# A change to a kernel

A Trainium2 kernel in raw Bass. Each change is traced through the code before it is run; then its result is given, and at the end why.

## The inputs

From the reference program:

~~~python
kernel_name = 'mk_adaln_d1_jaxref_r8_2f5bc7'
~~~

The reference program's inputs, by name, type and shape:

~~~text
L0_attn_x: float32 [16, 256, 128]
L0_attn_W_DQ: float32 [128, 32]
L0_attn_W_UQ: float32 [32, 128]
L0_attn_W_QR: float32 [32, 64]
L0_attn_W_DKV: float32 [128, 32]
L0_attn_W_UK: float32 [32, 128]
L0_attn_W_UV: float32 [32, 128]
L0_attn_W_KR: float32 [128, 4]
L0_attn_W_O: float32 [128, 128]
L0_ffn_norm_weight: float32 [128]
L0_ffn_router_weight: float32 [8, 128]
L0_ffn_gate_up_weight: float32 [8, 704, 128]
L0_ffn_down_weight: float32 [8, 128, 352]
L0_ffn_residual_alpha: float32 []
L0_c: float32 [16, 128]
L0_wmod: float32 [128, 768]
~~~

## The kernel

This version passes the check below. Parts that the changes do not touch are left out, as marked.

~~~python
import math
import numpy as np
import concourse.bass as bass
from concourse import mybir
from contextlib import ExitStack
B, S, D = 16, 256, 128
P = 128
T = S // P
H, DH, DR, DL = 16, 8, 4, 32
DQK = DH + DR
E, HID = 8, 352
HW = 3 * P
NT = B * T
NTOK = B * S
LN_EPS, RMS_EPS = 1e-5, 1e-6
SC = 1.0 / math.sqrt(DQK)
E_HI = float(np.exp(np.float32(80.0) * np.float32(SC)))
E_LO = float(np.exp(np.float32(-80.0) * np.float32(SC)))
HG = 8
QR = HG * DQK
NG = H // HG
COMBOS = [(0, 0), (0, 1), (1, 0), (0, 2), (2, 0), (1, 1)]
NC = len(COMBOS)
STAGES = (-2, -1, 0, 1, 2, 3)
KST = 96
NPAIR = H // 2
VW = 32
QBLK = NTOK // P + 1
QROWS = QBLK * P
DUMMY = E * QBLK
NBLK = (2 * NTOK) // P + E - 1
PAYW = D + 2
PADID = 1 << 20
C_ID, C_UT, C_ONE, C_MASK, C_TRIG, C_SIGN = 0, 128, 256, 384, 512, 1024
C_IOTA = C_SIGN + NG * QR
C_BASE0 = C_IOTA + E
C_ID0 = C_BASE0 + E
C_BLK = C_ID0 + 4
C_PAD = C_BLK + NBLK
CW = C_PAD + PAYW
W_A, W_B, W_QA, W_QB, W_K, W_V, W_O, W_R = 0, 128, 256, 448, 640, 832, 960, 1088
W_NW, W_AL, W_CT, WW = 1096, 1097, 1098, 1114
def adaln_kernel(nc, x, consts, wsmall, wmod, gup, down, out):
    fp32, bf16 = mybir.dt.float32, mybir.dt.bfloat16
    i32, u32 = mybir.dt.int32, mybir.dt.uint32
    ALU, ACT, AX = mybir.AluOpType, mybir.ActivationFunctionType, mybir.AxisListType
    queue = nc.dram_tensor("queue", [(DUMMY + 1) * P, PAYW], fp32).ap()
    ydram = nc.dram_tensor("ydram", [2 * NTOK, D], fp32).ap()
    qdram = nc.dram_tensor("qdram", [2, 3, QR, NG * S], bf16).ap()
    kdram = nc.dram_tensor("kdram", [2, 3, QR, NG * S], bf16).ap()
    modrow = nc.dram_tensor("modrow", [B, 5 * D], fp32).ap()
    ctx = ExitStack()
    with ctx:
        def sb(name, shape, dt=fp32):
            return ctx.enter_context(nc.sbuf_tensor(name, shape, dt))
        def sem(name):
            return ctx.enter_context(nc.semaphore(name))
        cst = sb("cst", [P, CW])
        ws = sb("ws", [P, WW])
        wm = sb("wm", [P, 6 * D])
        xall = sb("xall", [P, NT * D])
        gu = sb("gu", [P, E * 2 * HID])
        dn = sb("dn", [P, E * 3 * D])
# ... lines 64 to 68 left out
        rstd1 = sb("rstd1", [P, NT])
        shift1 = sb("shift1", [P, NT])
        tmp1 = sb("tmp1", [P, 2, NT])
        mhalf = sb("mhalf", [P, NT])
        epst = sb("epst", [P, 2 * T])
# ... lines 74 to 80 left out
        bc = sb("bc", [P, 2, 4 * D])
# ... lines 82 to 84 left out
        qs = sb("qs", [QR, 3, NG * S], bf16)
        ks = sb("ks", [QR, 3, NG * S], bf16)
        rq = sb("rq", [QR, NG * S])
        rk = sb("rk", [QR, NG * S])
        stq = sb("stq", [P, 2, H, S], bf16)
        stk = sb("stk", [P, 2, H, S], bf16)
        va = sb("va", [P, 2, T, H * VW])
        pt = sb("pt", [P, NPAIR, 2, 2 * S])
        ot = sb("ot", [P, 4, S])
        rden = sb("rden", [P, T, H])
        at = sb("at", [P, T, H * DH])
        aTs = sb("aTs", [P, S])
        wog = sb("wog", [P, D])
        st2 = sb("st2", [P, T, 6])
        mv2 = sb("mv2", [P, T, 2])
        ve2 = sb("ve2", [P, T])
        rstd2 = sb("rstd2", [P, T])
        t1 = sb("t1", [P, T, D])
        h2 = sb("h2", [P, T, D])
        gbh = sb("gbh", [P, T, D])
        h2Ts = sb("h2Ts", [P, S])
        sqj = sb("sqj", [P, D])
        ss = sb("ss", [P, T])
        ve3 = sb("ve3", [P, T])
        rstd3 = sb("rstd3", [P, T])
        pl = sb("pl", [P, 2, T, 2, PAYW])
# ... lines 111 to 123 left out
        dest = sb("dest", [P, 2, T * 2], u32)
        idf = sb("idf", [P, T * 2])
        SCB = [ctx.enter_context(nc.psum_tensor(f"SC{n}", [P, 2, 512], fp32)) for n in range(2)]
        OB, FA, FB, BK = (ctx.enter_context(nc.psum_tensor(n, [P, 512], fp32)) for n in ("OB", "FA", "FB", "BK"))
        ident = cst[:, C_ID:C_ID + P]
# ... lines 129 to 140 left out
        bc_in, scat = [s["bc_in0"], s["bc_in1"]], [s["scat0"], s["scat1"]]
        DMA = 16
        def need(eng, sm, value):
            if isinstance(value, int) and value <= 0:
                return
            eng.wait_ge(sm, value)
        def apart(eng):
            eng.wait_ge(s["cst_in"], DMA)
        def schedule(eng, emit):
            def stages(i):
                return [0 <= i - behind < B for behind in STAGES]
            for i in range(-2, 4):
                emit((0, i), *stages(i))
            with eng.Fori(2, 7) as j:
                emit((j, 0), *stages(4))
                emit((j, 1), *stages(5))
            for i in range(14, B + 3):
                emit((0, i), *stages(i))
        def batches(i):
            return [(i[0], i[1] - behind) for behind in STAGES]
        def num(b):
            return 2 * b[0] + b[1]
        def par(b):
            return b[1] % 2
        def half(b):
            return b[0] + b[1] // 2
        def xtile(b, t=0, n=T):
            if isinstance(b[0], int):
                return slice((num(b) * T + t) * D, (num(b) * T + t + n) * D)
            return bass.ds(b[0] * (2 * T * D) + (b[1] * T + t) * D, n * D)
        def col(b, n=1):
            if isinstance(b[0], int):
                return slice(num(b) * n, num(b) * n + n)
            return bass.ds(b[0] * (2 * n) + b[1] * n, n)
        first = ExitStack()
        block = first.enter_context(nc.Block())
        @block.sync
        def _(sp):
            xv = x.rearrange("b (t p) d -> p (b t) d", p=P)
            xs = xall[:, :].rearrange("p (n d) -> p n d", d=D)
            sp.dma_start(ws[:, :], wsmall).then_inc(s["ws_in"], DMA)
            sp.dma_start(wm[:, :], wmod).then_inc(s["wm_in"], DMA)
            for n in range(4):
                sp.dma_start(xs[:, 8 * n:8 * n + 8, :], xv[:, 8 * n:8 * n + 8, :]).then_inc(s["x_in"], DMA)
            sp.dma_start(cst[:, :], consts).then_inc(s["cst_in"], DMA)
            sp.dma_start(gu[:, :], gup).then_inc(s["w_in"], DMA)
            sp.dma_start(dn[:, :], down).then_inc(s["w_in"], DMA)
            sp.wait_ge(s["mrow_ready"], 1)
            sp.dma_start(modrow, mrow[:, :]).then_inc(s["modrow_out"], DMA)
            sp.wait_ge(s["cst_in"], DMA)
            sp.dma_start(queue[DUMMY * P:(DUMMY + 1) * P, :], cst[:, C_PAD:C_PAD + PAYW]).then_inc(s["dummy_out"], DMA)
            sp.wait_ge(s["modrow_out"], DMA)
            sp.wait_ge(s["z_stack"], 4)
            def load_bc(a):
                need(sp, s["base_ready"], num(a) - 1)
                src = modrow[col(a), 0:4 * D].to_broadcast([P, 4 * D])
                sp.dma_start(bc[:, par(a), :], src).then_inc(bc_in[par(a)], DMA)
            def part_out(parts, dram, arrived, ready, written, f):
                apart(sp)
                for r in ready:
                    need(sp, s[r], num(f) + 1)
                need(sp, s["pv_done"], 4 * num(f) - 7)
                sp.dma_start(dram[par(f)].rearrange("s q n -> q s n"), parts[:, :, :]).then_inc(s[written], DMA)
            def stack(dram, dst, arrived, written, side, f):
                need(sp, s[written], DMA * num(f) + DMA)
                need(sp, s["sc_done"], NPAIR * num(f) - NPAIR)
                for n, combo in enumerate(COMBOS):
                    sp.dma_start(dst[n * DQK:(n + 1) * DQK, par(f), :, :],
                                 dram[par(f), combo[side]].rearrange("(r h) (g n) -> r (h g) n", h=HG, g=NG))\
                      .then_inc(arrived[par(f)], DMA)
            def emit(i, front, vproj, attn, back, norm, route):
                f, v, a, r, u, q = batches(i)
                if front:
                    part_out(qs, qdram, stq_in, ("q1_ready", "q2_ready", "q3_ready"), "q_out", f)
                    part_out(ks, kdram, stk_in, ("k1_ready", "k2_ready", "k3_ready"), "k_out", f)
                if attn:
                    load_bc(a)
                if front:
                    stack(qdram, stq, stq_in, "q_out", 0, f)
                    stack(kdram, stk, stk_in, "k_out", 1, f)
            schedule(sp, emit)
        @block.tensor
        def _(pe):
# ... lines 224 to 236 left out
            def scores(a, p):
                if p == 0:
                    need(pe, stq_in[par(a)], (half(a) + 1) * (DMA * NC))
                    need(pe, stk_in[par(a)], (half(a) + 1) * (DMA * NC))
                need(pe, s["exp_done"], NPAIR * num(a) + (p - 1))
                for hh in range(2):
                    h = 2 * p + hh
                    dst = SCB[p % 2][:, hh, :]
                    mm(dst[:, 0:S], stk[0:KST, par(a), h, 0:P], stq[0:KST, par(a), h, 0:S], start=True, stop=True)
                    last = mm(dst[:, S:S + P], stk[0:KST, par(a), h, P:S], stq[0:KST, par(a), h, P:S],
                              start=True, stop=True)
                last.then_inc(s["sc_done"], 1)
# ... lines 249 to 261 left out
            def emit(i, front, vproj, attn, back, norm, route):
# ... lines 263 to 267 left out
                if route:
# ... lines 269 to 273 left out
                    R = FB[:, 0:3 * E]
# ... lines 275 to 370 left out
        @block.scalar
# ... lines 372 to 377 left out
            def exps(a, p):
                need(act, s["sc_done"], NPAIR * num(a) + (p + 1))
                need(act, s["pv_done"], 4 * num(a) + (p // 2 - 3))
                af(pt[:, p, :, 0:S + P], SCB[p % 2][:, :, 0:S + P], ACT.Exp, scale=SC)\
                    .then_inc(s["exp_done"], 1)
            def copy_out(a, hf):
                need(act, s["pv_done"], 4 * num(a) + (2 * hf + 2))
                need(act, s["ot_done"], num(a))
                af(ot[:, 2 * hf:2 * hf + 2, :].rearrange("p g n -> p (g n)"), OB[:, :], ACT.Copy)\
                    .then_inc(s["o_ready"], 1)
# ... lines 388 to 467 left out
        @block.vector
        def _(dve):
            V = nc.vector
# ... lines 471 to 522 left out
            def clip(a, p):
                need(dve, s["exp_done"], NPAIR * num(a) + (p + 1))
                diag = pt[:, p, :, :].rearrange("p h (n c) -> p (h n) c", c=2 * P)[:, :, 0:P]
                stt(out=diag, in0=diag, scalar=E_LO, in1=mask4[:, :, :], op0=ALU.max, op1=ALU.min)
                off = pt[:, p, :, P:2 * P]
                ts(off, off, E_LO, E_HI, ALU.max, ALU.min).then_inc(s["clip_done"], 1)
# ... lines 529 to 674 left out
        @block.gpsimd
        def _(pool):
            G = nc.gpsimd
            for st in (stq, stk):
                for par_ in range(2):
                    G.memset(st[64:KST, par_, :, :], 0.0).then_inc(s["z_stack"], 1)
            pool.wait_ge(s["z_stack"], 4)
            G.memset(epst[:, 0:T], LN_EPS)
            G.memset(epst[:, T:2 * T], RMS_EPS)
            G.memset(mhalf[:, :], -0.5).then_inc(s["z_half"], 1)
            G.memset(va[:, :, :, :], 1.0).then_inc(s["z_va"], 1)
            pool.wait_ge(s["z_half"], 1)
            pool.wait_ge(s["mv1_ready"], 1)
            G.tensor_tensor(rstd1[:, :], tmp1[:, 1, :], mhalf[:, :], ALU.pow).then_inc(s["rstd1_ready"], 1)
            def emit(i, front, vproj, attn, back, norm, route):
                f, v, a, r, u, q = batches(i)
                if norm:
                    need(pool, s["ss_ready"], 2 * num(u) + 2)
                    G.tensor_tensor(ve3[:, :], ss[:, :], epst[:, T:2 * T], ALU.add)\
                        .then_inc(s["ve3_ready"], 1)
                    need(pool, s["ve3_ready"], num(u) + 1)
                    need(pool, s["lg_ready"], num(u))
                    need(pool, s["pl_ready"], num(u))
                    G.tensor_tensor(rstd3[:, :], ve3[:, :], mhalf[:, 0:T], ALU.pow).then_inc(s["rstd3_ready"], 1)
                    for t in range(T):
                        last = G.tensor_tensor(gbh[:, t, :], h2[:, t, :], bc[:, par(u), 3 * D:4 * D], ALU.mult)
                    last.then_inc(s["gbh_ready"], 1)
                    need(pool, s["gbh_ready"], num(u) + 1)
                    G.tensor_tensor(xall[:, xtile(u)], xall[:, xtile(u)], gbh[:, :, :].rearrange("p t d -> p (t d)"),
                                    ALU.add).then_inc(s["base_ready"], 1)
                if back:
                    need(pool, bc_in[par(r)], (half(r) + 1) * DMA)
                    need(pool, s["wo_done"], num(r))
                    G.tensor_tensor(wog[:, :], ws[:, W_O:W_O + D], bc[:, par(r), 0:D], ALU.mult)\
                        .then_inc(s["wog_ready"], 1)
                if route:
                    apart(pool)
                    need(pool, s["dest_ready"], num(q) + 1)
                    need(pool, s["pl_ready"], num(q) + 1)
                    for t in range(T):
                        for k in range(2):
                            G.indirect_dma_start(
                                queue, bass.IndirectOffsetOnAxis(dest[:, par(q), 2 * t + k:2 * t + k + 1], 0),
                                pl[:, par(q), t, k, :], None).then_inc(scat[par(q)], DMA)
                if front:
                    need(pool, s["k2_ready"], num(f) + 1)
                    G.tensor_tensor(ks[:, 2, :], rk[:, :], ks[:, 1, :], ALU.subtract).then_inc(s["k3_ready"], 1)
                    need(pool, s["q2_ready"], num(f) + 1)
                    G.tensor_tensor(qs[:, 2, :], rq[:, :], qs[:, 1, :], ALU.subtract).then_inc(s["q3_ready"], 1)
                if back:
                    need(pool, s["mv2_ready"], num(r) + 1)
                    G.tensor_tensor(ve2[:, :], mv2[:, :, 1], epst[:, 0:T], ALU.add).then_inc(s["ve2_ready"], 1)
                    need(pool, s["ve2_ready"], num(r) + 1)
                    need(pool, s["h2_ready"], num(r))
                    G.tensor_tensor(rstd2[:, :], ve2[:, :], mhalf[:, 0:T], ALU.pow).then_inc(s["rstd2_ready"], 1)
            schedule(pool, emit)
        first.close()
        block = ctx.enter_context(nc.Block())
        NE1 = E - 1
        XBUF = 8
        UNR2 = XBUF
        M0, M1 = 2, (NBLK - 2) // UNR2
        cnt = sb("cnt", [P, E])
        cnti = sb("cnti", [P, E], i32)
        nbf = sb("nbf", [P, E])
        bend = sb("bend", [P, E])
        padi = sb("padi", [1, E], i32)
        wrow = sb("wrow", [P, E])
        ge = sb("ge", [1, NBLK, E])
        gw = sb("gw", [1, NBLK, NE1])
        bf_ = sb("bf_", [1, 3, NBLK])
        bi = sb("bi", [1, 2, NBLK], i32)
        xb = sb("xb", [P, XBUF, PAYW])
        xTs = sb("xTs", [P, 2, P])
        sg = sb("sg", [P, 2, HID])
        hid = sb("hid", [P, 2, HW])
        hTs = sb("hTs", [P, 2, HW])
        ysb = sb("ysb", [P, XBUF, D])
        gba = pt[:, 0:2, :, :].rearrange("p s h c -> p (s h c)").rearrange("p (b d) -> p b d", d=D)
        NCH = 8
        TCH = NT // NCH
        ybuf = [st[:, :, :, :].rearrange("p a h n -> p (a h n)").bitcast(fp32) for st in (stq, stk)]
        GUB, HB, XP, YP = SCB, (OB, FA), FB, BK
        names2 = """table_step table_ready pad_ready padded gu_ready gba_in xt_done xts_ready gu_done
            sg_ready hid_ready z_hid ht_done hts_ready y_done y_ready yin0 yin1 yin2 yin3 yin4 yin5 yin6 yin7
            sum1 sum2 sum3 out_done""".split()
        s.update({n: sem(n) for n in names2})
        xb_in = [sem(f"xb_in{n}") for n in range(XBUF)]
        yscat = [sem(f"yscat{n}") for n in range(XBUF)]
        def nb_(k):
            return UNR2 * k[0] + k[1]
        def slot(k):
            return k[1] % XBUF
        def uses(k):
            return k[0] + k[1] // XBUF
        def at_block(k):
            return slice(nb_(k), nb_(k) + 1) if isinstance(k[0], int) else bass.ds(k[0] * UNR2 + k[1], 1)
        def block_steps(eng, step):
            step((0, -2), True, False, False, False)
            step((0, -1), True, True, False, False)
            step((0, 0), True, True, True, False)
            for n in range(1, M0 * UNR2):
                step((0, n), True, True, True, True)
            with eng.Fori(M0, M1) as m:
                for n in range(UNR2):
                    step((m, n), True, True, True, True)
            for n in range(M1 * UNR2, NBLK - 2):
                step((0, n), True, True, True, True)
            step((0, NBLK - 2), False, True, True, True)
            step((0, NBLK - 1), False, False, True, True)
            step((0, NBLK), False, False, False, True)
        def plus(k, n):
            return (k[0], k[1] + n)
        @block.sync
        def _(sp):
            sp.wait_ge(s["pad_ready"], 1)
            for e in range(E):
                row = sp.value_load(padi[0:1, e:e + 1], min_val=0, max_val=DUMMY * P - P)
                sp.dma_start(queue[bass.ds(row, P), :], cst[:, C_PAD:C_PAD + PAYW]).then_inc(s["padded"], DMA)
            sp.wait_ge(scat[0], B // 2 * 4 * DMA)
            sp.wait_ge(scat[1], B // 2 * 4 * DMA)
            sp.wait_ge(s["dummy_out"], DMA)
            sp.wait_ge(s["padded"], E * DMA)
            sp.wait_ge(s["table_ready"], 1)
            def load(b):
                apart(sp)
                need(sp, yscat[slot(b)], uses(b) * DMA)
                row = sp.value_load(bi[0:1, 1, at_block(b)], min_val=0, max_val=DUMMY * P)
                sp.dma_start(xb[:, slot(b), :], queue[bass.ds(row, P), :]).then_inc(xb_in[slot(b)], DMA)
            for n in range(UNR2):
                load((0, n))
            gb_rows = modrow[:, 4 * D:5 * D].rearrange("(o b) d -> o b d", o=1)
            sp.dma_start(gba[:, :, :], gb_rows.to_broadcast([P, B, D])).then_inc(s["gba_in"], DMA)
            with sp.Fori(1, M1) as m:
                for n in range(UNR2):
                    load((m, n))
            for n in range(M1 * UNR2, NBLK):
                load((0, n))
            for n in range(XBUF):
                sp.wait_ge(yscat[n], (NBLK - n + XBUF - 1) // XBUF * DMA)
            yv = ydram.rearrange("(k n p) d -> p k n d", p=P, k=2)
            ov = out.rearrange("b (t p) d -> p (b t) d", p=P)
            for n in range(NCH):
                for k in range(2):
                    sp.dma_start(ybuf[k][:, n * TCH * D:(n + 1) * TCH * D].rearrange("p (t d) -> p t d", d=D),
                                 yv[:, k, n * TCH:(n + 1) * TCH, :]).then_inc(s[f"yin{n}"], DMA)
            for n in range(NCH):
                sp.wait_ge(s["sum3"], n + 1)
                sp.dma_start(ov[:, n * TCH:(n + 1) * TCH, :],
                             xall[:, n * TCH * D:(n + 1) * TCH * D].rearrange("p (t d) -> p t d", d=D))\
                  .then_inc(s["out_done"], DMA)
            sp.wait_ge(s["out_done"], NCH * DMA)
        @block.tensor
        def _(pe):
            mm = nc.tensor.matmul
            pe.wait_ge(s["table_ready"], 1)
            pe.wait_ge(s["gu_ready"], 1)
            pe.wait_ge(s["z_hid"], 1)
            REGS, LOADED = 8, 4
            experts = [pe.alloc_register(f"expert{n}") for n in range(REGS)]
            def load_experts(k):
                n = LOADED if not isinstance(k[0], int) else min(LOADED, NBLK - nb_(k))
                if n <= 0:
                    return
                at = slice(nb_(k), nb_(k) + n) if isinstance(k[0], int) else bass.ds(k[0] * UNR2 + k[1], n)
                pe.reg_load([experts[(k[1] + c) % REGS] for c in range(n)], bi[0:1, 0, at])
            def expert(b):
                return nc.snap(experts[b[1] % REGS]).with_bounds(min_val=0, max_val=E - 1)
            load_experts((0, 0))
            load_experts((0, LOADED - 3))
            def step(k, x, g, h, d):
                if g:
                    b = plus(k, 1)
                    need(pe, s["xts_ready"], nb_(b) + 1)
                    need(pe, s["hid_ready"], nb_(b) - 1)
                    e = expert(b)
                    for n in range(2):
                        last = mm(GUB[b[1] % 2][:, n, 0:HID], xTs[:, b[1] % 2, :],
                                  gu[:, bass.ds(e * (2 * HID) + n * HID, HID)], start=True, stop=True)
                    last.then_inc(s["gu_done"], 1)
                if x:
                    b = plus(k, 2)
                    need(pe, xb_in[slot(b)], (uses(b) + 1) * DMA)
                    need(pe, s["xts_ready"], nb_(b))
                    nc.tensor.transpose(XP[:, 0:P], xb[:, slot(b), 0:D], ident).then_inc(s["xt_done"], 1)
                if d:
                    b = plus(k, -1)
                    need(pe, s["hts_ready"], nb_(b) + 1)
                    need(pe, s["y_ready"], nb_(b))
                    e = expert(b)
                    for n in range(3):
                        last = mm(YP[:, 0:D], hTs[:, b[1] % 2, n * P:(n + 1) * P],
                                  dn[:, bass.ds(e * (3 * D) + n * D, D)], start=(n == 0), stop=(n == 2))
                    last.then_inc(s["y_done"], 1)
                if k[1] % LOADED == LOADED - 1 and k[1] > 0:
                    load_experts(plus(k, 2))
                if h:
                    need(pe, s["hid_ready"], nb_(k) + 1)
                    need(pe, s["hts_ready"], nb_(k) - 1)
                    for n in range(3):
                        last = nc.tensor.transpose(HB[k[1] % 2][:, n * P:(n + 1) * P],
                                                   hid[:, k[1] % 2, n * P:(n + 1) * P], ident)
                    last.then_inc(s["ht_done"], 1)
            block_steps(pe, step)
        @block.scalar
        def _(act):
            af = nc.scalar.activation
            act.wait_ge(s["w_in"], 2 * DMA)
            af(gu[:, :], gu[:, :], ACT.Copy, scale=ws[:, W_NW:W_NW + 1]).then_inc(s["gu_ready"], 1)
            def step(k, x, g, h, d):
                if g:
                    b = plus(k, 1)
                    need(act, s["gu_done"], nb_(b) + 1)
                    need(act, s["hid_ready"], nb_(b) - 1)
                    af(sg[:, b[1] % 2, :], GUB[b[1] % 2][:, 0, 0:HID], ACT.Silu).then_inc(s["sg_ready"], 1)
                if h:
                    need(act, s["ht_done"], nb_(k) + 1)
                    need(act, s["y_done"], nb_(k) - 1)
                    af(hTs[:, k[1] % 2, :], HB[k[1] % 2][:, 0:HW], ACT.Copy).then_inc(s["hts_ready"], 1)
            block_steps(act, step)
        @block.vector
        def _(dve):
            V = nc.vector
            tt, ts, stt, cp = V.tensor_tensor, V.tensor_scalar, V.scalar_tensor_tensor, V.tensor_copy
            steps = [0]
            def chain(ins):
                steps[0] += 1
                ins.then_inc(s["table_step"], 1)
                dve.wait_ge(s["table_step"], steps[0])
# ... lines 904 to 911 left out
            J = cst[0:1, C_BLK:C_BLK + NBLK]
# ... lines 913 to 926 left out
            def step(k, x, g, h, d):
                if x:
                    b = plus(k, 2)
                    need(dve, s["xt_done"], nb_(b) + 1)
                    need(dve, s["gu_done"], nb_(b) - 1)
                    cp(xTs[:, b[1] % 2, :], XP[:, 0:P]).then_inc(s["xts_ready"], 1)
                if g:
                    b = plus(k, 1)
                    need(dve, s["sg_ready"], nb_(b) + 1)
                    need(dve, s["ht_done"], nb_(b) - 1)
                    tt(hid[:, b[1] % 2, 0:HID], sg[:, b[1] % 2, :], GUB[b[1] % 2][:, 1, 0:HID], ALU.mult)\
                        .then_inc(s["hid_ready"], 1)
                if d:
                    b = plus(k, -1)
                    need(dve, s["y_done"], nb_(b) + 1)
                    need(dve, yscat[slot(b)], uses(b) * DMA)
                    ts(ysb[:, slot(b), :], YP[:, 0:D], xb[:, slot(b), D:D + 1], None, ALU.mult)\
                        .then_inc(s["y_ready"], 1)
# ... lines 945 to 957 left out
        def _(pool):
            G = nc.gpsimd
            below = G.to_reg(2 * NTOK - 2)
            bound = pool.alloc_register("bound")
            def step(k, x, g, h, d):
                if not d:
                    return
                b = plus(k, -1)
                need(pool, s["y_ready"], nb_(b) + 1)
                pool.reg_add(bound, below, 1)
                G.indirect_dma_start(ydram, bass.IndirectOffsetOnAxis(xb[:, slot(b), D + 1:D + 2].bitcast(u32), 0),
                                     ysb[:, slot(b), :], None, bounds_check=bound, oob_is_err=False)\
                 .then_inc(yscat[slot(b)], DMA)
            block_steps(pool, step)
            for n in range(NCH):
                pool.wait_ge(s["sum2"], n + 1)
                c0, c1 = n * TCH * D, (n + 1) * TCH * D
                G.tensor_tensor(xall[:, c0:c1], xall[:, c0:c1], ybuf[0][:, c0:c1], ALU.add).then_inc(s["sum3"], 1)
# ... lines 976 to 985 left out
    for n, row in enumerate((cos[0], sin[0], cos[1], sin[1])):
# ... lines 987 to 1039 left out
    dn = np.zeros((E, 3 * P, D), np.float32)
    dn[:, 0:HID, :] = a["L0_ffn_down_weight"].transpose(0, 2, 1)
    dn = np.ascontiguousarray(dn.reshape(E, 3, P, D).transpose(2, 0, 1, 3).reshape(P, E * 3 * D))
    return w, gup, dn
def kernel(**inputs):
# ... lines 1045 to 1047 left out
    w, gup, dn = host_layout(a)
# ... lines 1049 to 1051 left out
    args = [nc.dram_tensor(n, v.shape, mybir.dt.float32, kind="ExternalInput").ap() for n, v in arrays.items()]
    out = nc.dram_tensor("out", (B, S, D), mybir.dt.float32, kind="ExternalOutput").ap()
# ... lines 1054 to 1057 left out
~~~

## The check

Each version is built for the chip and then run in the instruction-level simulator with its race detector on. The run must end, and the outputs must be finite and agree with the reference within bounds. A version can fail by a data race, a semaphore race, a deadlock, NaN or inf, wrong values, a read of memory that it has not written, or a refusal by the build. The simulator fills memory that was never written with NaN and refuses most reads of bytes that still belong to an earlier tile.

## Change 1, to the kernel above

~~~diff
--- before.py
+++ after.py
@@ -172,8 +172,62 @@
             if isinstance(b[0], int):
                 return slice(num(b) * n, num(b) * n + n)
             return bass.ds(b[0] * (2 * n) + b[1] * n, n)
-        first = ExitStack()
-        block = first.enter_context(nc.Block())
+        NE1 = E - 1
+        XBUF = 8
+        UNR2 = XBUF
+        M0, M1 = 2, (NBLK - 2) // UNR2
+        cnt = sb("cnt", [P, E])
+        cnti = sb("cnti", [P, E], i32)
+        nbf = sb("nbf", [P, E])
+        bend = sb("bend", [P, E])
+        padi = sb("padi", [1, E], i32)
+        wrow = sb("wrow", [P, E])
+        ge = sb("ge", [1, NBLK, E])
+        gw = sb("gw", [1, NBLK, NE1])
+        bf_ = sb("bf_", [1, 3, NBLK])
+        bi = sb("bi", [1, 2, NBLK], i32)
+        xb = sb("xb", [P, XBUF, PAYW])
+        xTs = sb("xTs", [P, 2, P])
+        sg = sb("sg", [P, 2, HID])
+        hid = sb("hid", [P, 2, HW])
+        hTs = sb("hTs", [P, 2, HW])
+        ysb = sb("ysb", [P, XBUF, D])
+        gba = pt[:, 0:2, :, :].rearrange("p s h c -> p (s h c)").rearrange("p (b d) -> p b d", d=D)
+        NCH = 8
+        TCH = NT // NCH
+        ybuf = [st[:, :, :, :].rearrange("p a h n -> p (a h n)").bitcast(fp32) for st in (stq, stk)]
+        GUB, HB, XP, YP = SCB, (OB, FA), FB, BK
+        names2 = """table_step table_ready pad_ready padded gu_ready gba_in xt_done xts_ready gu_done
+            sg_ready hid_ready z_hid ht_done hts_ready y_done y_ready yin0 yin1 yin2 yin3 yin4 yin5 yin6 yin7
+            sum1 sum2 sum3 out_done""".split()
+        s.update({n: sem(n) for n in names2})
+        xb_in = [sem(f"xb_in{n}") for n in range(XBUF)]
+        yscat = [sem(f"yscat{n}") for n in range(XBUF)]
+        def nb_(k):
+            return UNR2 * k[0] + k[1]
+        def slot(k):
+            return k[1] % XBUF
+        def uses(k):
+            return k[0] + k[1] // XBUF
+        def at_block(k):
+            return slice(nb_(k), nb_(k) + 1) if isinstance(k[0], int) else bass.ds(k[0] * UNR2 + k[1], 1)
+        def block_steps(eng, step):
+            step((0, -2), True, False, False, False)
+            step((0, -1), True, True, False, False)
+            step((0, 0), True, True, True, False)
+            for n in range(1, M0 * UNR2):
+                step((0, n), True, True, True, True)
+            with eng.Fori(M0, M1) as m:
+                for n in range(UNR2):
+                    step((m, n), True, True, True, True)
+            for n in range(M1 * UNR2, NBLK - 2):
+                step((0, n), True, True, True, True)
+            step((0, NBLK - 2), False, True, True, True)
+            step((0, NBLK - 1), False, False, True, True)
+            step((0, NBLK), False, False, False, True)
+        def plus(k, n):
+            return (k[0], k[1] + n)
+        block = ctx.enter_context(nc.Block())
         @block.sync
         def _(sp):
             xv = x.rearrange("b (t p) d -> p (b t) d", p=P)
@@ -219,6 +273,47 @@
                     stack(qdram, stq, stq_in, "q_out", 0, f)
                     stack(kdram, stk, stk_in, "k_out", 1, f)
             schedule(sp, emit)
+            sp.wait_ge(s["pad_ready"], 1)
+            _, rows = nc.values_load_multi_w_load_instructions(
+                padi[0:1, :], engines=[mybir.EngineType.SP], min_val=0, max_val=DUMMY * P - P)
+            for row in rows:
+                sp.dma_start(queue[bass.ds(row, P), :], cst[:, C_PAD:C_PAD + PAYW]).then_inc(s["padded"], DMA)
+            sp.wait_ge(scat[0], B // 2 * 4 * DMA)
+            sp.wait_ge(scat[1], B // 2 * 4 * DMA)
+            sp.wait_ge(s["dummy_out"], DMA)
+            sp.wait_ge(s["padded"], E * DMA)
+            sp.wait_ge(s["table_ready"], 1)
+            def load(k, count):
+                first = nb_(k)
+                at = slice(first, first + count) if isinstance(k[0], int) else bass.ds(k[0] * UNR2, count)
+                apart(sp)
+                _, rows = nc.values_load_multi_w_load_instructions(
+                    bi[0:1, 1, at], engines=[mybir.EngineType.SP], min_val=0, max_val=DUMMY * P)
+                for n, row in enumerate(rows):
+                    b = plus(k, n)
+                    need(sp, yscat[slot(b)], uses(b) * DMA)
+                    sp.dma_start(xb[:, slot(b), :], queue[bass.ds(row, P), :]).then_inc(xb_in[slot(b)], DMA)
+            load((0, 0), UNR2)
+            sp.wait_ge(s["pv_done"], 4 * B)
+            gb_rows = modrow[:, 4 * D:5 * D].rearrange("(o b) d -> o b d", o=1)
+            sp.dma_start(gba[:, :, :], gb_rows.to_broadcast([P, B, D])).then_inc(s["gba_in"], DMA)
+            with sp.Fori(1, M1) as m:
+                load((m, 0), UNR2)
+            load((M1, 0), NBLK - M1 * UNR2)
+            for n in range(XBUF):
+                sp.wait_ge(yscat[n], (NBLK - n + XBUF - 1) // XBUF * DMA)
+            yv = ydram.rearrange("(k n p) d -> p k n d", p=P, k=2)
+            ov = out.rearrange("b (t p) d -> p (b t) d", p=P)
+            for n in range(NCH):
+                for k in range(2):
+                    sp.dma_start(ybuf[k][:, n * TCH * D:(n + 1) * TCH * D].rearrange("p (t d) -> p t d", d=D),
+                                 yv[:, k, n * TCH:(n + 1) * TCH, :]).then_inc(s[f"yin{n}"], DMA)
+            for n in range(NCH):
+                sp.wait_ge(s["sum3"], n + 1)
+                sp.dma_start(ov[:, n * TCH:(n + 1) * TCH, :],
+                             xall[:, n * TCH * D:(n + 1) * TCH * D].rearrange("p (t d) -> p t d", d=D))\
+                  .then_inc(s["out_done"], DMA)
+            sp.wait_ge(s["out_done"], NCH * DMA)
         @block.tensor
         def _(pe):
             mm = nc.tensor.matmul
@@ -368,6 +463,61 @@
                                   ws[:, W_V:W_V + P], start=True, stop=True)
                     last.then_inc(s["v_done"], 1)
             schedule(pe, emit)
+            mm = nc.tensor.matmul
+            pe.wait_ge(s["table_ready"], 1)
+            pe.wait_ge(s["gu_ready"], 1)
+            pe.wait_ge(s["exp_done"], NPAIR * B)
+            pe.wait_ge(s["o_ready"], 2 * B)
+            pe.wait_ge(s["rk_ready"], B)
+            pe.wait_ge(s["bank_free"], B)
+            pe.wait_ge(s["lg_ready"], B)
+            pe.wait_ge(s["z_hid"], 1)
+            REGS, LOADED = 8, 4
+            experts = [pe.alloc_register(f"expert{n}") for n in range(REGS)]
+            def load_experts(k):
+                n = LOADED if not isinstance(k[0], int) else min(LOADED, NBLK - nb_(k))
+                if n <= 0:
+                    return
+                at = slice(nb_(k), nb_(k) + n) if isinstance(k[0], int) else bass.ds(k[0] * UNR2 + k[1], n)
+                pe.reg_load([experts[(k[1] + c) % REGS] for c in range(n)], bi[0:1, 0, at])
+            def expert(b):
+                return nc.snap(experts[b[1] % REGS]).with_bounds(min_val=0, max_val=E - 1)
+            load_experts((0, 0))
+            load_experts((0, LOADED - 3))
+            def step(k, x, g, h, d):
+                if g:
+                    b = plus(k, 1)
+                    need(pe, s["xts_ready"], nb_(b) + 1)
+                    need(pe, s["hid_ready"], nb_(b) - 1)
+                    e = expert(b)
+                    for n in range(2):
+                        last = mm(GUB[b[1] % 2][:, n, 0:HID], xTs[:, b[1] % 2, :],
+                                  gu[:, bass.ds(e * (2 * HID) + n * HID, HID)], start=True, stop=True)
+                    last.then_inc(s["gu_done"], 1)
+                if x:
+                    b = plus(k, 2)
+                    need(pe, xb_in[slot(b)], (uses(b) + 1) * DMA)
+                    need(pe, s["xts_ready"], nb_(b))
+                    nc.tensor.transpose(XP[:, 0:P], xb[:, slot(b), 0:D], ident).then_inc(s["xt_done"], 1)
+                if d:
+                    b = plus(k, -1)
+                    need(pe, s["hts_ready"], nb_(b) + 1)
+                    need(pe, s["y_ready"], nb_(b))
+                    e = expert(b)
+                    for n in range(3):
+                        last = mm(YP[:, 0:D], hTs[:, b[1] % 2, n * P:(n + 1) * P],
+                                  dn[:, bass.ds(e * (3 * D) + n * D, D)], start=(n == 0), stop=(n == 2))
+                    last.then_inc(s["y_done"], 1)
+                if k[1] % LOADED == LOADED - 1 and k[1] > 0:
+                    load_experts(plus(k, 2))
+                if h:
+                    need(pe, s["hid_ready"], nb_(k) + 1)
+                    need(pe, s["hts_ready"], nb_(k) - 1)
+                    for n in range(3):
+                        last = nc.tensor.transpose(HB[k[1] % 2][:, n * P:(n + 1) * P],
+                                                   hid[:, k[1] % 2, n * P:(n + 1) * P], ident)
+                    last.then_inc(s["ht_done"], 1)
+            block_steps(pe, step)
         @block.scalar
         def _(act):
             af = nc.scalar.activation
@@ -465,6 +615,20 @@
                     af(va[:, par(v), :, :].rearrange("p t (h v) -> p (t h) v", v=VW)[:, :, 0:DH],
                        FB[:, 0:S].rearrange("p (n v) -> p n v", v=DH), ACT.Copy).then_inc(s["v_ready"], 1)
             schedule(act, emit)
+            af = nc.scalar.activation
+            act.wait_ge(s["w_in"], 2 * DMA)
+            af(gu[:, :], gu[:, :], ACT.Copy, scale=ws[:, W_NW:W_NW + 1]).then_inc(s["gu_ready"], 1)
+            def step(k, x, g, h, d):
+                if g:
+                    b = plus(k, 1)
+                    need(act, s["gu_done"], nb_(b) + 1)
+                    need(act, s["hid_ready"], nb_(b) - 1)
+                    af(sg[:, b[1] % 2, :], GUB[b[1] % 2][:, 0, 0:HID], ACT.Silu).then_inc(s["sg_ready"], 1)
+                if h:
+                    need(act, s["ht_done"], nb_(k) + 1)
+                    need(act, s["y_done"], nb_(k) - 1)
+                    af(hTs[:, k[1] % 2, :], HB[k[1] % 2][:, 0:HW], ACT.Copy).then_inc(s["hts_ready"], 1)
+            block_steps(act, step)
         @block.vector
         def _(dve):
             V = nc.vector
@@ -672,228 +836,6 @@
                 if attn:
                     clip(a, 7)
             schedule(dve, emit)
-        @block.gpsimd
-        def _(pool):
-            G = nc.gpsimd
-            for st in (stq, stk):
-                for par_ in range(2):
-                    G.memset(st[64:KST, par_, :, :], 0.0).then_inc(s["z_stack"], 1)
-            pool.wait_ge(s["z_stack"], 4)
-            G.memset(epst[:, 0:T], LN_EPS)
-            G.memset(epst[:, T:2 * T], RMS_EPS)
-            G.memset(mhalf[:, :], -0.5).then_inc(s["z_half"], 1)
-            G.memset(va[:, :, :, :], 1.0).then_inc(s["z_va"], 1)
-            pool.wait_ge(s["z_half"], 1)
-            pool.wait_ge(s["mv1_ready"], 1)
-            G.tensor_tensor(rstd1[:, :], tmp1[:, 1, :], mhalf[:, :], ALU.pow).then_inc(s["rstd1_ready"], 1)
-            def emit(i, front, vproj, attn, back, norm, route):
-                f, v, a, r, u, q = batches(i)
-                if norm:
-                    need(pool, s["ss_ready"], 2 * num(u) + 2)
-                    G.tensor_tensor(ve3[:, :], ss[:, :], epst[:, T:2 * T], ALU.add)\
-                        .then_inc(s["ve3_ready"], 1)
-                    need(pool, s["ve3_ready"], num(u) + 1)
-                    need(pool, s["lg_ready"], num(u))
-                    need(pool, s["pl_ready"], num(u))
-                    G.tensor_tensor(rstd3[:, :], ve3[:, :], mhalf[:, 0:T], ALU.pow).then_inc(s["rstd3_ready"], 1)
-                    for t in range(T):
-                        last = G.tensor_tensor(gbh[:, t, :], h2[:, t, :], bc[:, par(u), 3 * D:4 * D], ALU.mult)
-                    last.then_inc(s["gbh_ready"], 1)
-                    need(pool, s["gbh_ready"], num(u) + 1)
-                    G.tensor_tensor(xall[:, xtile(u)], xall[:, xtile(u)], gbh[:, :, :].rearrange("p t d -> p (t d)"),
-                                    ALU.add).then_inc(s["base_ready"], 1)
-                if back:
-                    need(pool, bc_in[par(r)], (half(r) + 1) * DMA)
-                    need(pool, s["wo_done"], num(r))
-                    G.tensor_tensor(wog[:, :], ws[:, W_O:W_O + D], bc[:, par(r), 0:D], ALU.mult)\
-                        .then_inc(s["wog_ready"], 1)
-                if route:
-                    apart(pool)
-                    need(pool, s["dest_ready"], num(q) + 1)
-                    need(pool, s["pl_ready"], num(q) + 1)
-                    for t in range(T):
-                        for k in range(2):
-                            G.indirect_dma_start(
-                                queue, bass.IndirectOffsetOnAxis(dest[:, par(q), 2 * t + k:2 * t + k + 1], 0),
-                                pl[:, par(q), t, k, :], None).then_inc(scat[par(q)], DMA)
-                if front:
-                    need(pool, s["k2_ready"], num(f) + 1)
-                    G.tensor_tensor(ks[:, 2, :], rk[:, :], ks[:, 1, :], ALU.subtract).then_inc(s["k3_ready"], 1)
-                    need(pool, s["q2_ready"], num(f) + 1)
-                    G.tensor_tensor(qs[:, 2, :], rq[:, :], qs[:, 1, :], ALU.subtract).then_inc(s["q3_ready"], 1)
-                if back:
-                    need(pool, s["mv2_ready"], num(r) + 1)
-                    G.tensor_tensor(ve2[:, :], mv2[:, :, 1], epst[:, 0:T], ALU.add).then_inc(s["ve2_ready"], 1)
-                    need(pool, s["ve2_ready"], num(r) + 1)
-                    need(pool, s["h2_ready"], num(r))
-                    G.tensor_tensor(rstd2[:, :], ve2[:, :], mhalf[:, 0:T], ALU.pow).then_inc(s["rstd2_ready"], 1)
-            schedule(pool, emit)
-        first.close()
-        block = ctx.enter_context(nc.Block())
-        NE1 = E - 1
-        XBUF = 8
-        UNR2 = XBUF
-        M0, M1 = 2, (NBLK - 2) // UNR2
-        cnt = sb("cnt", [P, E])
-        cnti = sb("cnti", [P, E], i32)
-        nbf = sb("nbf", [P, E])
-        bend = sb("bend", [P, E])
-        padi = sb("padi", [1, E], i32)
-        wrow = sb("wrow", [P, E])
-        ge = sb("ge", [1, NBLK, E])
-        gw = sb("gw", [1, NBLK, NE1])
-        bf_ = sb("bf_", [1, 3, NBLK])
-        bi = sb("bi", [1, 2, NBLK], i32)
-        xb = sb("xb", [P, XBUF, PAYW])
-        xTs = sb("xTs", [P, 2, P])
-        sg = sb("sg", [P, 2, HID])
-        hid = sb("hid", [P, 2, HW])
-        hTs = sb("hTs", [P, 2, HW])
-        ysb = sb("ysb", [P, XBUF, D])
-        gba = pt[:, 0:2, :, :].rearrange("p s h c -> p (s h c)").rearrange("p (b d) -> p b d", d=D)
-        NCH = 8
-        TCH = NT // NCH
-        ybuf = [st[:, :, :, :].rearrange("p a h n -> p (a h n)").bitcast(fp32) for st in (stq, stk)]
-        GUB, HB, XP, YP = SCB, (OB, FA), FB, BK
-        names2 = """table_step table_ready pad_ready padded gu_ready gba_in xt_done xts_ready gu_done
-            sg_ready hid_ready z_hid ht_done hts_ready y_done y_ready yin0 yin1 yin2 yin3 yin4 yin5 yin6 yin7
-            sum1 sum2 sum3 out_done""".split()
-        s.update({n: sem(n) for n in names2})
-        xb_in = [sem(f"xb_in{n}") for n in range(XBUF)]
-        yscat = [sem(f"yscat{n}") for n in range(XBUF)]
-        def nb_(k):
-            return UNR2 * k[0] + k[1]
-        def slot(k):
-            return k[1] % XBUF
-        def uses(k):
-            return k[0] + k[1] // XBUF
-        def at_block(k):
-            return slice(nb_(k), nb_(k) + 1) if isinstance(k[0], int) else bass.ds(k[0] * UNR2 + k[1], 1)
-        def block_steps(eng, step):
-            step((0, -2), True, False, False, False)
-            step((0, -1), True, True, False, False)
-            step((0, 0), True, True, True, False)
-            for n in range(1, M0 * UNR2):
-                step((0, n), True, True, True, True)
-            with eng.Fori(M0, M1) as m:
-                for n in range(UNR2):
-                    step((m, n), True, True, True, True)
-            for n in range(M1 * UNR2, NBLK - 2):
-                step((0, n), True, True, True, True)
-            step((0, NBLK - 2), False, True, True, True)
-            step((0, NBLK - 1), False, False, True, True)
-            step((0, NBLK), False, False, False, True)
-        def plus(k, n):
-            return (k[0], k[1] + n)
-        @block.sync
-        def _(sp):
-            sp.wait_ge(s["pad_ready"], 1)
-            for e in range(E):
-                row = sp.value_load(padi[0:1, e:e + 1], min_val=0, max_val=DUMMY * P - P)
-                sp.dma_start(queue[bass.ds(row, P), :], cst[:, C_PAD:C_PAD + PAYW]).then_inc(s["padded"], DMA)
-            sp.wait_ge(scat[0], B // 2 * 4 * DMA)
-            sp.wait_ge(scat[1], B // 2 * 4 * DMA)
-            sp.wait_ge(s["dummy_out"], DMA)
-            sp.wait_ge(s["padded"], E * DMA)
-            sp.wait_ge(s["table_ready"], 1)
-            def load(b):
-                apart(sp)
-                need(sp, yscat[slot(b)], uses(b) * DMA)
-                row = sp.value_load(bi[0:1, 1, at_block(b)], min_val=0, max_val=DUMMY * P)
-                sp.dma_start(xb[:, slot(b), :], queue[bass.ds(row, P), :]).then_inc(xb_in[slot(b)], DMA)
-            for n in range(UNR2):
-                load((0, n))
-            gb_rows = modrow[:, 4 * D:5 * D].rearrange("(o b) d -> o b d", o=1)
-            sp.dma_start(gba[:, :, :], gb_rows.to_broadcast([P, B, D])).then_inc(s["gba_in"], DMA)
-            with sp.Fori(1, M1) as m:
-                for n in range(UNR2):
-                    load((m, n))
-            for n in range(M1 * UNR2, NBLK):
-                load((0, n))
-            for n in range(XBUF):
-                sp.wait_ge(yscat[n], (NBLK - n + XBUF - 1) // XBUF * DMA)
-            yv = ydram.rearrange("(k n p) d -> p k n d", p=P, k=2)
-            ov = out.rearrange("b (t p) d -> p (b t) d", p=P)
-            for n in range(NCH):
-                for k in range(2):
-                    sp.dma_start(ybuf[k][:, n * TCH * D:(n + 1) * TCH * D].rearrange("p (t d) -> p t d", d=D),
-                                 yv[:, k, n * TCH:(n + 1) * TCH, :]).then_inc(s[f"yin{n}"], DMA)
-            for n in range(NCH):
-                sp.wait_ge(s["sum3"], n + 1)
-                sp.dma_start(ov[:, n * TCH:(n + 1) * TCH, :],
-                             xall[:, n * TCH * D:(n + 1) * TCH * D].rearrange("p (t d) -> p t d", d=D))\
-                  .then_inc(s["out_done"], DMA)
-            sp.wait_ge(s["out_done"], NCH * DMA)
-        @block.tensor
-        def _(pe):
-            mm = nc.tensor.matmul
-            pe.wait_ge(s["table_ready"], 1)
-            pe.wait_ge(s["gu_ready"], 1)
-            pe.wait_ge(s["z_hid"], 1)
-            REGS, LOADED = 8, 4
-            experts = [pe.alloc_register(f"expert{n}") for n in range(REGS)]
-            def load_experts(k):
-                n = LOADED if not isinstance(k[0], int) else min(LOADED, NBLK - nb_(k))
-                if n <= 0:
-                    return
-                at = slice(nb_(k), nb_(k) + n) if isinstance(k[0], int) else bass.ds(k[0] * UNR2 + k[1], n)
-                pe.reg_load([experts[(k[1] + c) % REGS] for c in range(n)], bi[0:1, 0, at])
-            def expert(b):
-                return nc.snap(experts[b[1] % REGS]).with_bounds(min_val=0, max_val=E - 1)
-            load_experts((0, 0))
-            load_experts((0, LOADED - 3))
-            def step(k, x, g, h, d):
-                if g:
-                    b = plus(k, 1)
-                    need(pe, s["xts_ready"], nb_(b) + 1)
-                    need(pe, s["hid_ready"], nb_(b) - 1)
-                    e = expert(b)
-                    for n in range(2):
-                        last = mm(GUB[b[1] % 2][:, n, 0:HID], xTs[:, b[1] % 2, :],
-                                  gu[:, bass.ds(e * (2 * HID) + n * HID, HID)], start=True, stop=True)
-                    last.then_inc(s["gu_done"], 1)
-                if x:
-                    b = plus(k, 2)
-                    need(pe, xb_in[slot(b)], (uses(b) + 1) * DMA)
-                    need(pe, s["xts_ready"], nb_(b))
-                    nc.tensor.transpose(XP[:, 0:P], xb[:, slot(b), 0:D], ident).then_inc(s["xt_done"], 1)
-                if d:
-                    b = plus(k, -1)
-                    need(pe, s["hts_ready"], nb_(b) + 1)
-                    need(pe, s["y_ready"], nb_(b))
-                    e = expert(b)
-                    for n in range(3):
-                        last = mm(YP[:, 0:D], hTs[:, b[1] % 2, n * P:(n + 1) * P],
-                                  dn[:, bass.ds(e * (3 * D) + n * D, D)], start=(n == 0), stop=(n == 2))
-                    last.then_inc(s["y_done"], 1)
-                if k[1] % LOADED == LOADED - 1 and k[1] > 0:
-                    load_experts(plus(k, 2))
-                if h:
-                    need(pe, s["hid_ready"], nb_(k) + 1)
-                    need(pe, s["hts_ready"], nb_(k) - 1)
-                    for n in range(3):
-                        last = nc.tensor.transpose(HB[k[1] % 2][:, n * P:(n + 1) * P],
-                                                   hid[:, k[1] % 2, n * P:(n + 1) * P], ident)
-                    last.then_inc(s["ht_done"], 1)
-            block_steps(pe, step)
-        @block.scalar
-        def _(act):
-            af = nc.scalar.activation
-            act.wait_ge(s["w_in"], 2 * DMA)
-            af(gu[:, :], gu[:, :], ACT.Copy, scale=ws[:, W_NW:W_NW + 1]).then_inc(s["gu_ready"], 1)
-            def step(k, x, g, h, d):
-                if g:
-                    b = plus(k, 1)
-                    need(act, s["gu_done"], nb_(b) + 1)
-                    need(act, s["hid_ready"], nb_(b) - 1)
-                    af(sg[:, b[1] % 2, :], GUB[b[1] % 2][:, 0, 0:HID], ACT.Silu).then_inc(s["sg_ready"], 1)
-                if h:
-                    need(act, s["ht_done"], nb_(k) + 1)
-                    need(act, s["y_done"], nb_(k) - 1)
-                    af(hTs[:, k[1] % 2, :], HB[k[1] % 2][:, 0:HW], ACT.Copy).then_inc(s["hts_ready"], 1)
-            block_steps(act, step)
-        @block.vector
-        def _(dve):
             V = nc.vector
             tt, ts, stt, cp = V.tensor_tensor, V.tensor_scalar, V.scalar_tensor_tensor, V.tensor_copy
             steps = [0]
@@ -957,6 +899,60 @@
         @block.gpsimd
         def _(pool):
             G = nc.gpsimd
+            for st in (stq, stk):
+                for par_ in range(2):
+                    G.memset(st[64:KST, par_, :, :], 0.0).then_inc(s["z_stack"], 1)
+            pool.wait_ge(s["z_stack"], 4)
+            G.memset(epst[:, 0:T], LN_EPS)
+            G.memset(epst[:, T:2 * T], RMS_EPS)
+            G.memset(mhalf[:, :], -0.5).then_inc(s["z_half"], 1)
+            G.memset(va[:, :, :, :], 1.0).then_inc(s["z_va"], 1)
+            pool.wait_ge(s["z_half"], 1)
+            pool.wait_ge(s["mv1_ready"], 1)
+            G.tensor_tensor(rstd1[:, :], tmp1[:, 1, :], mhalf[:, :], ALU.pow).then_inc(s["rstd1_ready"], 1)
+            def emit(i, front, vproj, attn, back, norm, route):
+                f, v, a, r, u, q = batches(i)
+                if norm:
+                    need(pool, s["ss_ready"], 2 * num(u) + 2)
+                    G.tensor_tensor(ve3[:, :], ss[:, :], epst[:, T:2 * T], ALU.add)\
+                        .then_inc(s["ve3_ready"], 1)
+                    need(pool, s["ve3_ready"], num(u) + 1)
+                    need(pool, s["lg_ready"], num(u))
+                    need(pool, s["pl_ready"], num(u))
+                    G.tensor_tensor(rstd3[:, :], ve3[:, :], mhalf[:, 0:T], ALU.pow).then_inc(s["rstd3_ready"], 1)
+                    for t in range(T):
+                        last = G.tensor_tensor(gbh[:, t, :], h2[:, t, :], bc[:, par(u), 3 * D:4 * D], ALU.mult)
+                    last.then_inc(s["gbh_ready"], 1)
+                    need(pool, s["gbh_ready"], num(u) + 1)
+                    G.tensor_tensor(xall[:, xtile(u)], xall[:, xtile(u)], gbh[:, :, :].rearrange("p t d -> p (t d)"),
+                                    ALU.add).then_inc(s["base_ready"], 1)
+                if back:
+                    need(pool, bc_in[par(r)], (half(r) + 1) * DMA)
+                    need(pool, s["wo_done"], num(r))
+                    G.tensor_tensor(wog[:, :], ws[:, W_O:W_O + D], bc[:, par(r), 0:D], ALU.mult)\
+                        .then_inc(s["wog_ready"], 1)
+                if route:
+                    apart(pool)
+                    need(pool, s["dest_ready"], num(q) + 1)
+                    need(pool, s["pl_ready"], num(q) + 1)
+                    for t in range(T):
+                        for k in range(2):
+                            G.indirect_dma_start(
+                                queue, bass.IndirectOffsetOnAxis(dest[:, par(q), 2 * t + k:2 * t + k + 1], 0),
+                                pl[:, par(q), t, k, :], None).then_inc(scat[par(q)], DMA)
+                if front:
+                    need(pool, s["k2_ready"], num(f) + 1)
+                    G.tensor_tensor(ks[:, 2, :], rk[:, :], ks[:, 1, :], ALU.subtract).then_inc(s["k3_ready"], 1)
+                    need(pool, s["q2_ready"], num(f) + 1)
+                    G.tensor_tensor(qs[:, 2, :], rq[:, :], qs[:, 1, :], ALU.subtract).then_inc(s["q3_ready"], 1)
+                if back:
+                    need(pool, s["mv2_ready"], num(r) + 1)
+                    G.tensor_tensor(ve2[:, :], mv2[:, :, 1], epst[:, 0:T], ALU.add).then_inc(s["ve2_ready"], 1)
+                    need(pool, s["ve2_ready"], num(r) + 1)
+                    need(pool, s["h2_ready"], num(r))
+                    G.tensor_tensor(rstd2[:, :], ve2[:, :], mhalf[:, 0:T], ALU.pow).then_inc(s["rstd2_ready"], 1)
+            schedule(pool, emit)
+            G = nc.gpsimd
             below = G.to_reg(2 * NTOK - 2)
             bound = pool.alloc_register("bound")
             def step(k, x, g, h, d):
@@ -969,6 +965,7 @@
                                      ysb[:, slot(b), :], None, bounds_check=bound, oob_is_err=False)\
                  .then_inc(yscat[slot(b)], DMA)
             block_steps(pool, step)
+            pool.wait_ge(s["base_ready"], B)
             for n in range(NCH):
                 pool.wait_ge(s["sum2"], n + 1)
                 c0, c1 = n * TCH * D, (n + 1) * TCH * D
~~~

### Trace

1. Hunks in order.
- Hunk 1: moves the phase-2 tiles (`cnt` to `ysb`), the aliases `gba` (on `pt`), `ybuf` (on `stq`, `stk`), `GUB, HB, XP, YP = SCB, (OB, FA), FB, BK`, the semaphores `names2`, `xb_in`, `yscat` and the helpers ahead of one single `nc.Block()`.
- Hunk 2: SP phase 2 follows `schedule(sp, emit)`; rows of `padi` and `bi` are loaded eight at a time; new wait `pv_done >= 4 * B` before the `gba` DMA.
- Hunk 3: PE phase 2 appended; new waits on `exp_done`, `o_ready`, `rk_ready`, `bank_free`, `lg_ready`.
- Hunk 4: ACT phase 2 appended, no new wait.
- Hunk 5: the old blocks and `first.close()` are deleted; DVE phase 2 follows `schedule(dve, emit)` with no new wait.
- Hunks 6 and 7: Pool phase 1 is placed ahead of Pool phase 2; new wait `base_ready >= B`.

2. Space: the same tiles and semaphores are held in `ctx` as before, only earlier. Nothing grows.

3. What is removed: `first.close()` ended the first block before any phase-2 instruction. The Trainium skill (Trainium Architecture — The Big Picture) states that engines run in parallel and synchronize only through semaphores. So each phase-2 access that conflicts with a phase-1 access of another engine now needs a semaphore chain.

4. Numbers: NBLK = 64 + 7 = 71, M1 = 69 // 8 = 8, QBLK = 33, DUMMY = 264. SP loads blocks 0-7, then m = 1..7 gives 8-63, then `load((8, 0), 7)` gives 64-70. For the last call `first` = 64, slice 64:71. For b = (8, 6): slot 6, uses 8, wait `yscat6 >= 128`, as the old (0, 70) gave. The loop form `bass.ds(k[0] * UNR2, count)` has k[1] = 0, so it matches `at_block`. Every block is loaded once.

5. Early row loads: `bi` is read after `table_ready >= 1` and `padi` after `pad_ready >= 1`. Reading eight rows ahead of the `yscat` waits touches only `bi`, which no printed line writes again. How many SP registers `values_load_multi_w_load_instructions` takes, inside and outside `Fori`, the Trainium skill does not say; a refusal cannot be derived from the printed lines.

6. `gba` over `pt[:, 0:2]`. Phase-1 writers are `exps` (ACT) and `clip` (DVE); the readers are the PV matmuls counted by `pv_done`, four per batch. SP waits for 64, the last of batch 15. The PV code is left out. `clip_done` exists for it, and the values in `pt` flow exps, clip, PV, so 64 comes after the last write of pairs 0 and 1. Shape: 2·2·512 = 2048 = 16·128. The new wait closes this.

7. `ybuf` over `stq`, `stk`. Last readers are the `scores` matmuls of batch 15; last writers are SP's `stack` DMAs, waited for in `scores` at p == 0. SP has passed `pv_done >= 64` and all `yscat` totals before the `yin` DMAs. Chain: scores, `sc_done`, exps, clip, PV, `pv_done`. Ordered.

8. PSUM reuse by PE. `GUB = SCB`: last read by `exps`, wait 8·16 = 128. `HB[0] = OB`: last read by `copy_out`, two per batch, wait 32. `FA`, `FB`, `BK` are paired with `rk_ready`, `bank_free`, `lg_ready` at 16; their readers are in left-out lines. One printed reader of `FB` is the ACT copy that raises `v_ready`. No wait names it, but `gu_ready` comes from a later ACT instruction. `R = FB[:, 0:3 * E]` of the last route is read before the counts exist that `table_ready` stands for. No fault shows in the printed lines.

9. `gu` scaled in place by ACT: waits `w_in >= 32`, both DMAs, full count. It reads `ws[:, W_NW]`, loaded under `ws_in`; ACT's phase-1 work depends on matmuls over `ws`. PE waits on `gu_ready`. Closed.

10. The pad DMAs into `queue`. SP: `sp.wait_ge(s["pad_ready"], 1)`, then eight DMAs writing `queue[bass.ds(row, P), :]`, 128 rows each, and only afterwards `wait_ge(scat[0], 512)` and `wait_ge(scat[1], 512)`. Pool writes the same tensor in `route`: four `indirect_dma_start(queue, ...dest...)` per batch, counted on `scat[par(q)]`. Is the last scatter, q = 15 at step i = 18, ordered with the pads?

11. Chain for the scatter: Pool waits `dest_ready >= 16` and `pl_ready >= 16`, then issues. Chain for the pads: DVE ends `schedule` and then raises `pad_ready`. Both start from DVE's route work for batch 15 and then branch. SP's earlier waits at this point are phase-1 ones (`base_ready`, `q_out`, `k_out`, `sc_done`, `pv_done` among them); none covers the scatters of batch 15. The Trainium skill (DMA: Bandwidth & Descriptors) says nothing orders DMAs across the 16 engines and only the full completion count proves that data landed. So on the printed lines the four scatters of batch 15 and the eight pads can be in flight together. DVE's table lines 904-911 and 913-926 are left out and unchanged by the diff.

12. Do they write the same rows? Each expert owns 33 blocks, one more than 4096 tokens fill. A 128-row pad is bounded by DUMMY·128 − 128 = 33664. With QROWS = 4224 and at most 4096 rows per expert, a pad that begins at the first free row (base + count) always fits: 4096 + 128 = 4224. That is the reason for the `+ 1` in `QBLK`. The alternative, a pad aligned to the last partial block, is tested against the passing order: there the pads were issued after the block end and before the `scat` waits, and an aligned pad would have overwritten tokens of earlier batches already landed in that block. The passing result rules it out. Pads cover rows at or above the final count, scatters rows below it.

13. Correction to step 11: the two streams are unordered but byte-disjoint, so the question closes on addresses. The readers, the `xb` loads, come after `scat[0] >= 512`, `scat[1] >= 512`, `dummy_out >= 16`, `padded >= 128`. Count check: 8 batches per parity × 4 DMAs × 16 = 512.

14. DVE seam. The first table instructions read counts that DVE's own route stage wrote for batch 15. The Trainium skill (VectorE: DVE Perf Modes) warns that a same-engine read after write is stale without a semaphore or an intervening op. The block end used to stand there, and hunk 5 adds no DVE wait. The last route instruction and the first table instruction are both left out, so the printed lines neither show nor close this read.

15. Pool seam. `xall` is written by the `norm` add (`base_ready`, 16 in all) and read and written again by the final add; `base_ready >= B` precedes it. The DVE sums in lines 945-957 are left out; they follow `yin`, which follows Pool's later scatters. The output DMA waits `sum3 >= n + 1`. Closed.

16. Deadlock: each new value equals a total reached in phase 1 (128, 32, 64, 16), by the multipliers in the printed `need` lines; `rk_ready` and `bank_free` totals are not printed. No phase-1 wait depends on phase 2.

17. Weighing. No printed line gives a certain fault. The riskiest new access is the pad write into `queue` beside the last scatters, closed by disjoint rows and by the `scat` and `padded` waits before the reads; next is the `gba` DMA, closed by `sp.wait_ge(s["pv_done"], 4 * B)`. The open risk is the DVE seam of step 14 and the unprinted PSUM readers of step 8, either of which would appear as a data race. The forecast is a pass, with a data race as the near alternative.

Verdict before the run: it passes the check (chance of passing: 52 in 100).

### Result

The version passed the check.

## Why change 1 passed

A near version failed with a data race:

~~~text
RaceCondition: Single-core race (core 0)
READ(xall) without proper synchronization with prior op WRITE(xall) which is Pool instruction #230, but this READ is only synchronized with Pool instructions through #229.
Prior Instruction I-6353 :  PL TensorTensor wait:S[gbh_ready]>=16 out=[dt.float32@xall_set+3840:[[4096, 128], [1, 256]]] in=[dt.float32@xall_set+3840:[[4096, 128], [1, 256]], dt.float32@gbh_set:[[256, 128], [1, 256]]] op=AluOpType.add  update:S[base_ready]++1
[cut]
~~~

From that version to this one:

~~~diff
--- before.py
+++ after.py
@@ -966,4 +966,5 @@
                  .then_inc(yscat[slot(b)], DMA)
             block_steps(pool, step)
+            pool.wait_ge(s["base_ready"], B)
             for n in range(NCH):
                 pool.wait_ge(s["sum2"], n + 1)
~~~

Dropping `first.close()` removes the block end that ordered phase 1 before phase 2 in the earlier kernel, so each conflicting pair of accesses across the phases, pairs of PE matmuls or transposes apart, needs an order of its own, here a semaphore chain, either a new wait or one that is already there. The thinnest place is `xall`.

Pool's `norm` add for batch 15 writes columns 15·256 = 3840 to 4096 and raises `base_ready` to 16. It is Pool's last phase-1 tensor instruction; only scatters follow. The highest other printed wait on `base_ready`, in `load_bc`, reaches 14. The final add reads these columns in chunk n = 7 (3584 to 4096).

The near version's message names this write: I-6353, `xall_set+3840`, 256 wide, Pool instruction #230. The read is synchronized only through #229, likely the multiply behind `gbh_ready >= 16`. The reader is cut off; it is likely the final Pool add. The only differing line, `pool.wait_ge(s["base_ready"], B)`, orders that add after the write.

If the reader is that add, the message means that neither Pool program order nor the DMA completions that `sum2` likely follows counted as ordering that write; the pass shows that a wait on its own semaphore does. The Trainium skill (GPSIMD Engine Reference) states a narrower hazard, a read of partitions that a different core wrote. Here both adds are elementwise on the same partitions, so on that reading the checker is stricter than that page. Neither version was run on the chip (not run).

The trace in hindsight. Step 15 decided it: it paired the `norm` add with the final add on `xall` and named the `base_ready >= B` wait. Step 17 ranked the `queue` pads and `gba` as riskiest and omitted `xall`, where the near version broke.

Steps 6, 8, 9, 14 and 16 leaned on left-out lines. Step 12 inferred the pad rows without seeing how `padi` is computed. The pass settles the register doubt of step 5; for the simulator only, it settles the PSUM readers of step 8, the pads beside the scatters in steps 10 to 13, and the DVE seam of step 14.

To carry over. When two blocks of a raw Bass kernel are merged, list each buffer that phase 1 writes last and phase 2 reads. Check that the reader waits for the final count of the writer's semaphore, or is ordered after that write through a chain that covers it, even when both run on Pool.
